# Hand-synchronised raw-engine version of a full block: layernorm, 16-head causal attention over head pairs, projection, int4-plus-LoRA gate with SiLU, residual

A Trainium2 kernel in raw Bass, reviewed for correctness before it was run.

## The reference

~~~python
import numpy as np
import jax
import jax.numpy as jnp
def _softmax(x, axis=-1):
    return jax.nn.softmax(x, axis=axis)
def _gelu(x):
    return jax.nn.gelu(x, approximate=True)
def _silu(x):
    return jax.nn.silu(x)
def _sigmoid(x):
    return jax.nn.sigmoid(x)
def _layernorm(x, axis=-1, eps=1e-05):
    m = jnp.mean(x, axis=axis, keepdims=True)
    v = jnp.var(x, axis=axis, keepdims=True)
    return (x - m) / jnp.sqrt(v + eps)
def _scatter_add(tgt, idx, src, axis=0):
    return tgt.at[idx].add(src)
def _segment_sum(src, seg, n):
    return jax.ops.segment_sum(src, seg, n)
kernel_name = 'mk_recurrent_d1_jaxref_r8_bbd420'
def setup_inputs(seed: int=0):
    np.random.seed(seed)
    _w = jnp.asarray
    def _L0_attn_setup():
        import jax, jax.numpy as jnp
        import numpy as np
        B, S, E, H, Dh = (2, 256, 128, 16, 64)
        key = jax.random.key(seed)
        ks = jax.random.split(key, 8)
        w = 0.02
        return {'x': jax.random.normal(ks[0], (B, S, E), jnp.float32), 'Wq': jax.random.normal(ks[1], (H, Dh, E), jnp.float32) * w, 'bq': jax.random.normal(ks[2], (H, Dh), jnp.float32) * w, 'Wk': jax.random.normal(ks[3], (H, Dh, E), jnp.float32) * w, 'bk': jax.random.normal(ks[4], (H, Dh), jnp.float32) * w, 'Wv': jax.random.normal(ks[5], (H, Dh, E), jnp.float32) * w, 'bv': jax.random.normal(ks[6], (H, Dh), jnp.float32) * w, 'proj': jax.random.normal(ks[7], (H * Dh, E), jnp.float32) * w}
    _L0_attn_in = _L0_attn_setup()
    def _L0_ffn_setup():
        import jax, jax.numpy as jnp
        import numpy as np
        INT4_QMAX = 7.0
        def simulate_quantize_int4(w):
            scale = jnp.max(jnp.abs(w)) / INT4_QMAX
            q = jnp.clip(jnp.round(w / scale), -8.0, 7.0)
            return q * scale
        key = jax.random.key(seed)
        k_x, k_w, k_bias, k_a, k_b = jax.random.split(key, 5)
        d_in, features, rank = (128, 128, 16)
        x = jax.random.normal(k_x, (4, 1024, d_in), dtype=jnp.float32)
        kernel = jax.random.normal(k_w, (d_in, features), dtype=jnp.float32)
        bias = jax.random.normal(k_bias, (features,), dtype=jnp.float32)
        a = jax.random.normal(k_a, (d_in, rank), dtype=jnp.float32) * (1.0 / np.sqrt(d_in))
        b = jax.random.normal(k_b, (rank, features), dtype=jnp.float32) * 0.01
        return {'x': x, 'kernel': kernel, 'bias': bias, 'a': a, 'b': b}
    _L0_ffn_in = _L0_ffn_setup()
    _d = {'L0_attn_x': _L0_attn_in['x'], 'L0_attn_Wq': _L0_attn_in['Wq'], 'L0_attn_bq': _L0_attn_in['bq'], 'L0_attn_Wk': _L0_attn_in['Wk'], 'L0_attn_bk': _L0_attn_in['bk'], 'L0_attn_Wv': _L0_attn_in['Wv'], 'L0_attn_bv': _L0_attn_in['bv'], 'L0_attn_proj': _L0_attn_in['proj'], 'L0_ffn_kernel': _L0_ffn_in['kernel'], 'L0_ffn_bias': _L0_ffn_in['bias'], 'L0_ffn_a': _L0_ffn_in['a'], 'L0_ffn_b': _L0_ffn_in['b']}
    _x0 = _d['L0_attn_x']
    _d['L0_attn_x'] = jax.random.normal(jax.random.fold_in(jax.random.key(seed), 1), (4, 1024, 128), dtype=_x0.dtype)
    del _x0
    return _d
def reference(L0_attn_x, L0_attn_Wq, L0_attn_bq, L0_attn_Wk, L0_attn_bk, L0_attn_Wv, L0_attn_bv, L0_attn_proj, L0_ffn_kernel, L0_ffn_bias, L0_ffn_a, L0_ffn_b):
    def _L0_attn_ref(x, Wq, bq, Wk, bk, Wv, bv, proj):
        import jax, jax.numpy as jnp
        import numpy as np
        B, S, E, H, Dh = (2, 256, 128, 16, 64)
        b, s, e = x.shape
        h, dh, _ = Wq.shape
        scale = jnp.sqrt(jnp.asarray(dh, x.dtype))
        q = jnp.einsum('bse,hde->bhsd', x, Wq) + bq[None, :, None, :]
        k = jnp.einsum('bse,hde->bhsd', x, Wk) + bk[None, :, None, :]
        v = jnp.einsum('bse,hde->bhsd', x, Wv) + bv[None, :, None, :]
        causal = jnp.triu(jnp.ones((s, s), bool), 1)
        scores = jnp.einsum('bhsd,bhtd->bhst', q, k) / scale
        scores = jnp.where(causal[None, None], -jnp.inf, scores)
        att = jax.nn.softmax(scores, axis=-1) / scale
        z = jnp.einsum('bhst,bhtd->bhsd', att, v)
        z = z.reshape(b, s, h * dh)
        return z @ proj
    def _L0_ffn_ref(x, kernel, bias, a, b):
        import jax, jax.numpy as jnp
        import numpy as np
        INT4_QMAX = 7.0
        def simulate_quantize_int4(w):
            scale = jnp.max(jnp.abs(w)) / INT4_QMAX
            q = jnp.clip(jnp.round(w / scale), -8.0, 7.0)
            return q * scale
        w = simulate_quantize_int4(kernel)
        y = jnp.einsum('bsd,df->bsf', x, w) + bias
        lora = jnp.einsum('bsr,rf->bsf', jnp.einsum('bsd,dr->bsr', x, a), b)
        return y + lora
    x = L0_attn_x
    xn = _layernorm(x, axis=-1)
    s = _L0_attn_ref(xn, L0_attn_Wq, L0_attn_bq, L0_attn_Wk, L0_attn_bk, L0_attn_Wv, L0_attn_bv, L0_attn_proj)
    g = _silu(_L0_ffn_ref(xn, L0_ffn_kernel, L0_ffn_bias, L0_ffn_a, L0_ffn_b))
    x = x + s * g
    return x
_drawn_inputs = setup_inputs
def setup_inputs(seed=0):
    import zlib
    import numpy as np
    out = dict(_drawn_inputs(seed))
    spreads = {}
    factors = {'L0_attn_Wq': 8.0,
     'L0_attn_bq': 8.0,
     'L0_attn_Wk': 8.0,
     'L0_attn_bk': 8.0,
     'L0_attn_Wv': 4.568,
     'L0_attn_bv': 4.16,
     'L0_attn_proj': 3.116,
     'L0_ffn_kernel': 3.774,
     'L0_ffn_bias': 8.0,
     'L0_ffn_a': 8.0,
     'L0_ffn_b': 8.0}
    for name, (base, spread) in spreads.items():
        noise = np.random.default_rng([zlib.crc32(name.encode()), seed]).standard_normal(out[name].shape)
        drawn = base * np.exp(spread * noise) if base else spread * noise
        out[name] = jnp.asarray(drawn.astype(out[name].dtype))
    for name, factor in factors.items():
        out[name] = (out[name] * factor).astype(out[name].dtype)
    return out
~~~

## The kernel

A first version; none has passed the check yet.

The kernel splits the work into 32 units (8 head pairs by 4 batches). It software-pipelines them over all five engines from one shared list of items, with unit 0 peeled, seven trips of a four-unit loop, and three units plus a tail unrolled. Scores are formed transposed in float32r with hi/lo splits, and the negated row maximum rides along as a 65th contraction row, so exp needs no per-query bias. P·V takes even and odd queries separately, so that the reference's reshape without a transpose becomes a plain 128×128 transpose. The int4-rounded kernel and the LoRA product are merged once into a single gate weight.

~~~python
import concourse.bass as bass
from concourse import mybir
from contextlib import ExitStack
F32 = mybir.dt.float32
F32R = mybir.dt.float32r
ALU = mybir.AluOpType
ACT = mybir.ActivationFunctionType
AX = mybir.AxisListType
P = 128
B, S, E = 4, 1024, 128
H, D = 16, 64
HP = H // 2
T = S // P
HALF = 4 * P
R = 16
EPS = 1e-5
SCALE = float(D) ** 0.5
QMAX, QMIN = 7.0, -8.0
ROUND = 1.5 * 2.0 ** 23
LOW = -3.0e38
PIECES = [[(0, 0, 4)], [(1, 1, 3), (3, 3, 1)], [(2, 2, 2)],
          [(0, 4, 4)], [(1, 4, 4)], [(2, 4, 4)], [(3, 4, 4)], [(4, 4, 4)], [(5, 5, 3), (7, 7, 1)], [(6, 6, 2)]]
NPC = len(PIECES)
FIRST_OF, LAST_OF = {0: 0, 1: 3}, {0: 2, 1: 9}
MASKED = [k for k in range(NPC) if any(j == s for j, s, _ in PIECES[k])]
MAXES = [(i, 0, P * (i + 1), True) for i in range(4)]
for _i in range(4, T):
    MAXES += [(_i, 0, HALF, False), (_i, HALF, P * (_i - 3), True)]
NMX = len(MAXES)
LAG = 2
SLOTS = 4
UNITS = B * HP
BODY = range(1, 1 + B)
LOOPS = (UNITS - 1) // B
REST = range(1 + B * LOOPS, UNITS)
def unit_items(u):
    items = []
    for k in range(2 * NPC):
        items.append(("score", u, k))
        if k >= LAG:
            items.append(("pv", u, k - LAG))
        elif u:
            items.append(("pv", u - 1, 2 * NPC + k - LAG))
        if k == 1:
            items.append(("maxT", u, 1))
        if k == 3 and u:
            items.append(("zT", u - 1, 1))
        if k == 6 and u:
            items.append(("proj", u - 1, 0))
        if k == 16:
            items.append(("zT", u, 0))
        if u % B == 0 and k == 9:
            items.append(("gate", u, 0))
        if u % B == 1 and k == 2:
            items.append(("gateT", u - 1, 0))
        if u + 1 < UNITS:
            if k < 4:
                items.append(("qk", u + 1, k))
            if k in (4, 5):
                items.append(("v", u + 1, k - 4))
            if 7 <= k < 19:
                items += [("max", u + 1, n) for n in range(2 * (k - 7), 2 * (k - 6))]
            if k == 14:
                items.append(("maxT", u + 1, 0))
        if u % B == 2 and u + 2 < UNITS and k in (8, 10):
            items.append(("w", u + 2, (k - 8) // 2))
    return items
PRE = [("w", 0, 0), ("w", 0, 1)] + [("qk", 0, n) for n in range(4)] + [("v", 0, 0), ("v", 0, 1)]
PRE += [("max", 0, n) for n in range(2 * NMX)] + [("maxT", 0, 0)]
TAIL = [("pv", UNITS - 1, 2 * NPC - 2), ("pv", UNITS - 1, 2 * NPC - 1), ("zT", UNITS - 1, 1), ("proj", UNITS - 1, 0)]
TURN_KINDS = ("qk", "v", "maxT", "zT", "proj", "w", "gate", "gateT")
TURNS = [x for x in PRE + [y for u in range(UNITS) for y in unit_items(u)] + TAIL if x[0] in TURN_KINDS]
LOOP_TURN = TURNS.index(next(x for x in unit_items(1) if x[0] in TURN_KINDS))
PERIOD = sum(x[0] in TURN_KINDS for u in BODY for x in unit_items(u))
assert PERIOD % 2 == 0
PER_PAIR = ("w", "gate", "gateT")
def attention_kernel(nc, x, Wq, bq, Wk, bk, Wv, bv, proj, kern, bias, lora_a, lora_b, out):
    x_t = x.rearrange("b (t p) e -> p (b t) e", p=P)
    w_rows = [w.rearrange("h d e -> (h d) e") for w in (Wq, Wk, Wv)]
    b_cols = [w.rearrange("h d -> d h") for w in (bq, bk)]
    bv_row = bv.rearrange("h d -> (h d)").rearrange("(a n) -> a n", a=1)
    ctx = ExitStack()
    with ctx:
        def sb(name, shape, dt=F32):
            return ctx.enter_context(nc.sbuf_tensor(name, shape, dt))
        x_sb = sb("x_sb", [P, B * T, E])
        xn = sb("xn", [P, B * T, E])
        gate_sb = sb("gate_sb", [P, B, E])
        out_sb = sb("out_sb", [P, 2, E])
        xT_hi = sb("xT_hi", [P, B * S], F32R)
        xT_lo = sb("xT_lo", [P, B * S], F32R)
        w_nat = sb("w_nat", [P, 3, E])
        wT_hi = sb("wT_hi", [P, 3 * P], F32R)
        wT_lo = sb("wT_lo", [P, 3 * P], F32R)
        b_all = sb("b_all", [D, 2, H])
        b_act = sb("b_act", [D, 2, 2])
        b_dve = sb("b_dve", [D, 2, 2])
        bv_all = sb("bv_all", [P, H * D])
        bv_cur = sb("bv_cur", [P, P])
        pj = sb("pj", [P, HP * E])
        QA = sb("QA", [P, 2, 2, S], F32R)
        KA = sb("KA", [P, 2, 2, S], F32R)
        QB = sb("QB", [D + 1, 2, 2, S], F32R)
        KB = sb("KB", [D + 1, 2, 2, S], F32R)
        V = sb("V", [P, 2, T, 2, D + 1])
        probs = sb("probs", [P, SLOTS, HALF])
        z = sb("z", [P, 4, 2, P])
        zT = sb("zT", [P, 8, 2, D])
        mx = sb("mx", [P, 2, 12])
        neg_max = sb("neg_max", [T, 2, P], F32R)
        rden = sb("rden", [P, 2, 4])
        causal = sb("causal", [P, HALF])
        ident = sb("ident", [P, P])
        gw_hi = sb("gw_hi", [P, P], F32R)
        gw_lo = sb("gw_lo", [P, P], F32R)
        g_bias = sb("g_bias", [P, 1])[:, :]
        g_exp = sb("g_exp", [P, HALF])
        g_den = sb("g_den", [P, HALF])
        gT = sb("gT", [P, HALF])
        stats = probs[:, 0, 0:B * T * 6].rearrange("p (t k) -> p t k", k=6)
        mv = probs[:, 1, 0:B * T * 2].rearrange("p (t k) -> p t k", k=2)
        kw = probs[:, 2, 0:P]
        kw_q = probs[:, 2, P:2 * P]
        kw_sum = probs[:, 2, 2 * P:3 * P]
        la = z[:, 0, 0, 0:R]
        laT = z[0:R, 0, 1, :]
        lb = z[0:R, 1, 0, :]
        kmax = z[:, 1, 1, 0:8]
        minus_half = z[:, 2, 0, 0:T]
        ones_row = z[0:1, 2, 1, :]
        kmax_row = z[0:1, 3, 0, 0:8]
        bank = [ctx.enter_context(nc.psum_tensor(f"bank{i}", [P, HALF], F32)) for i in range(8)]
        score_ps, max_ps, z_ps, turn_ps = bank[0:2], bank[2:4], bank[4:6], bank[6:8]
        count = {}
        def sem(name, per, pair=False, weight=1, lead=0):
            count[name] = (ctx.enter_context(nc.semaphore(name)), per, pair, weight, lead)
            return name
        scores_ready = sem("scores_ready", 2 * NPC)
        probs_used = sem("probs_used", 2 * NPC)
        maxes_ready = sem("maxes_ready", 2 * NMX)
        turns = dict(qk=4, v=2, maxT=2, zT=2, proj=1, w=2, gate=1, gateT=1)
        turn_ready = {k: sem(f"{k}_ready", n, pair=k in PER_PAIR) for k, n in turns.items()}
        probs_ready = sem("probs_ready", 2 * NPC)
        hi_ready = sem("hi_ready", 4 * 2)
        zT_copied = sem("zT_copied", 2)
        w_hi_ready = sem("w_hi_ready", 2, pair=True)
        g_abs_ready = sem("g_abs_ready", 1, pair=True)
        g_exp_ready = sem("g_exp_ready", 1, pair=True)
        gate_stored = sem("gate_stored", 1, pair=True)
        lo_ready = sem("lo_ready", 4)
        v_stored = sem("v_stored", 2)
        maxes_used = sem("maxes_used", 2 * NMX)
        mx_ready = sem("mx_ready", 2)
        neg_max_ready = sem("neg_max_ready", 2)
        rden_ready = sem("rden_ready", 4)
        z_stored = sem("z_stored", 4)
        gated = sem("gated", 1, lead=1)
        out_ready = sem("out_ready", 1)
        w_lo_ready = sem("w_lo_ready", 2, pair=True)
        g_steps = sem("g_steps", 5, pair=True)
        gT_ready = sem("gT_ready", 1, pair=True)
        masked_ready = sem("masked_ready", 2 * len(MASKED))
        qA_filled = sem("qA_filled", 1, weight=16)
        kB_filled = sem("kB_filled", 1, weight=16)
        max_row = [sem(f"max_row{h}", 1, weight=16) for h in range(2)]
        w_loaded = sem("w_loaded", 3, pair=True, weight=16)
        out_written = sem("out_written", 1, weight=16, lead=2)
        def inc(ins, name):
            ins.then_inc(count[name][0], count[name][3])
        def wait(eng, name, hp, u, n):
            s, per, pair, weight, lead = count[name]
            fixed = ((u // B if pair else u) * per + n + lead) * weight
            if isinstance(hp, int):
                assert hp == 0
                if fixed > 0:
                    eng.wait_ge(s, fixed)
            else:
                assert fixed > 0, (name, u, n)
                eng.wait_ge(s, hp * ((1 if pair else B) * per * weight) + fixed)
        def freed(turn):
            kind, u, n = turn
            name = {"qk": lo_ready, "v": v_stored, "maxT": neg_max_ready, "zT": zT_copied, "proj": gated,
                    "w": w_lo_ready, "gate": g_steps, "gateT": gate_stored}[kind]
            return name, u, n + 1
        def turn_bank(turn):
            return turn_ps[(TURNS.index(turn) - LOOP_TURN) % 2]
        def run(eng, item):
            for x in PRE + unit_items(0):
                item(0, *x)
            with eng.Fori(0, LOOPS) as hp:
                for u in BODY:
                    for x in unit_items(u):
                        item(hp, *x)
            for u in REST:
                for x in unit_items(u):
                    item(0, *x)
            for x in TAIL:
                item(0, *x)
        s_x = [ctx.enter_context(nc.semaphore(f"x_loaded{b}")) for b in range(B)]
        names = ("consts_loaded", "pj_loaded", "gw_loaded", "ident_zero", "ident_ready", "causal_ready", "ones_ready", "pow_ready", "var_eps_done",
                 "fixed_ready", "stats_done", "mv_done", "rstd_done", "xn_done", "xnT_ready", "xT_hi_ready",
                 "xT_lo_ready", "kmax_ready", "kmaxT_ready", "kmax_row_ready", "kmax_all_ready",
                 "laT_ready", "laT_copied", "ab_ready", "gw_step", "gw_ready", "max_seen", "probs_seen",)
        s = {n: ctx.enter_context(nc.semaphore(n)) for n in names}
        block = ctx.enter_context(nc.Block())
        @block.sync
        def _(sp):
            sp.dma_start(x_sb[:, 0:T, :], x_t[:, 0:T, :]).then_inc(s_x[0], 16)
            sp.dma_start(b_all[:, 0, :], b_cols[0], allow_slow_non_contiguous=True).then_inc(s["consts_loaded"], 16)
            sp.dma_start(b_all[:, 1, :], b_cols[1], allow_slow_non_contiguous=True).then_inc(s["consts_loaded"], 16)
            sp.dma_start(bv_all[:, :], bv_row.partition_broadcast(P)).then_inc(s["consts_loaded"], 16)
            for b in range(1, B):
                sp.dma_start(x_sb[:, b * T:(b + 1) * T, :], x_t[:, b * T:(b + 1) * T, :]).then_inc(s_x[b], 16)
            sp.dma_start(pj[:, :].rearrange("p (c e) -> p c e", e=E), proj.rearrange("(c p) e -> p c e", p=P)).then_inc(s["pj_loaded"], 16)
            def item(hp, kind, u, n):
                par = u % 2
                if (kind, n) == ("qk", 1):
                    wait(sp, hi_ready, hp, u, 4)
                    inc(sp.dma_start(QA[D:P, par, :, :].bitcast(F32), QA[0:D, par, :, :].bitcast(F32)), qA_filled)
                elif (kind, n) == ("qk", 3):
                    wait(sp, hi_ready, hp, u, 8)
                    inc(sp.dma_start(KB[0:D, par, :, :].bitcast(F32), KA[0:D, par, :, :].bitcast(F32)), kB_filled)
                elif kind == "maxT":
                    wait(sp, neg_max_ready, hp, u, n + 1)
                    inc(sp.dma_start(QB[D:D + 1, par, n, :].bitcast(F32), neg_max[:, n, :].bitcast(F32)), max_row[n])
                elif kind == "proj":
                    wait(sp, out_ready, hp, u, 1)
                    wait(sp, out_written, hp, u, 0)
                    inc(sp.dma_start(out[u % B, bass.ds((hp + u // B) * P, P), :], out_sb[:, par, :]), out_written)
            sp.sem_inc(count[out_written][0], 2 * 16)
            run(sp, item)
            wait(sp, out_written, 0, UNITS, 0)
        @block.gpsimd
        def _(pool):
            def load_pair(pair):
                for i, w in enumerate(w_rows):
                    inc(pool.dma_start(w_nat[:, i, :], w[bass.ds(pair * P, P), :]), w_loaded)
            load_pair(0)
            pool.dma_start(kw, kern).then_inc(s["gw_loaded"], 16)
            pool.dma_start(la, lora_a).then_inc(s["gw_loaded"], 16)
            pool.dma_start(lb, lora_b).then_inc(s["gw_loaded"], 16)
            pool.dma_start(g_bias, bias.rearrange("(p a) -> p a", a=1)).then_inc(s["gw_loaded"], 16)
            pool.memset(minus_half, -0.5).then_inc(s["pow_ready"], 1)
            pool.memset(ident[:, :], 0.0).then_inc(s["ident_zero"], 1)
            pool.memset(causal[:, :], 0.0).then_inc(s["ident_zero"], 1)
            pool.wait_ge(s["ident_zero"], 2)
            pool.affine_select(out=ident[:, :], in_=ident[:, :], compare_op=ALU.not_equal, fill=1.0, base=0,
                               pattern=[[-1, P]], channel_multiplier=1).then_inc(s["ident_ready"], 1)
            pool.affine_select(out=causal[:, HALF - P:HALF], in_=causal[:, HALF - P:HALF], compare_op=ALU.is_ge,
                               fill=LOW, base=0, pattern=[[-1, P]], channel_multiplier=1).then_inc(s["causal_ready"], 1)
            pool.memset(ones_row, 1.0).then_inc(s["ones_ready"], 1)
            for par in range(2):
                pool.memset(V[:, par, :, :, D:D + 1], SCALE).then_inc(s["fixed_ready"], 1)
            pool.wait_ge(s["pow_ready"], 1)
            for b in range(B):
                var = mv[:, b * T:(b + 1) * T, 1]
                pool.wait_ge(s["var_eps_done"], b + 1)
                pool.tensor_tensor(out=var, in0=var, in1=minus_half, op=ALU.pow).then_inc(s["rstd_done"], 1)
            def item(hp, kind, u, n):
                if kind == "w" and n == 1:
                    wait(pool, turn_ready["w"], hp, u, 2)
                    load_pair((hp + u // B + 1) % HP)
                elif kind == "score" and n % NPC in MASKED:
                    segments = PIECES[n % NPC]
                    slot = probs[:, n % SLOTS, :].rearrange("p (t n) -> p t n", n=P)
                    diag = slot[:, 0::3, :] if len(segments) == 2 else slot[:, 0:1, :]
                    wait(pool, probs_ready, hp, u, n + 1)
                    pool.sem_inc(s["probs_seen"], 1)
                    inc(pool.affine_select(out=diag, in_=diag, compare_op=ALU.is_ge, fill=0.0, base=0,
                                           pattern=[[0, len(segments)], [1, P]], channel_multiplier=-1), masked_ready)
            run(pool, item)
            wait(pool, w_loaded, 0, UNITS, 3)
        @block.scalar
        def _(act):
            for n in range(2 * B):
                act.wait_ge(s["xnT_ready"], n + 1)
                nc.scalar.activation(xT_hi[:, n * HALF:(n + 1) * HALF], bank[n][:, :], ACT.Copy
                                     ).then_inc(s["xT_hi_ready"], 1)
            act.wait_ge(s["consts_loaded"], 48)
            act.wait_ge(s["gw_loaded"], 64)
            def item(hp, kind, u, n):
                turn, par = (kind, u, n), u % 2
                if kind == "score":
                    wait(act, scores_ready, hp, u, n + 1)
                    wait(act, probs_used, hp, u, n + 1 - SLOTS)
                    cols = P * sum(w for _, _, w in PIECES[n % NPC])
                    inc(nc.scalar.activation(probs[:, n % SLOTS, 0:cols], score_ps[n % 2][:, 0:cols], ACT.Exp,
                                             scale=1.0 / SCALE), probs_ready)
                elif kind == "qk":
                    which, half = n // 2, n % 2
                    wait(act, turn_ready[kind], hp, u, n + 1)
                    if u % B == 0 and n == 0:
                        wait(act, w_hi_ready, hp, u, 2)
                    for h in range(2):
                        dst = (QA, KA)[which][0:D, par, h, half * HALF:(half + 1) * HALF]
                        inc(nc.scalar.activation(dst, turn_bank(turn)[h * D:(h + 1) * D, :], ACT.Identity,
                                                 bias=b_act[:, which, h:h + 1]), hi_ready)
                elif kind == "zT":
                    wait(act, turn_ready[kind], hp, u, n + 1)
                    if n == 0:
                        wait(act, turn_ready["proj"], hp, u, 0)
                    for tp in range(2):
                        row = (2 * n + tp) * 16
                        src = turn_bank(turn)[:, tp * 2 * P:(tp + 1) * 2 * P].rearrange("p (h a c) -> p c h a", h=2, c=8)
                        ins = nc.scalar.copy(zT[:, :, :, row:row + 16], src)
                    inc(ins, zT_copied)
                elif kind == "w":
                    wait(act, turn_ready[kind], hp, u, n + 1)
                    cols = slice(0, 2 * P) if n == 0 else slice(2 * P, 3 * P)
                    if n == 0:
                        wait(act, hi_ready, hp, u, 0)
                        nc.scalar.copy(b_act[:, :, :], b_all[:, :, bass.ds((hp + u // B) * 2, 2)])
                    inc(nc.scalar.activation(wT_hi[:, cols], turn_bank(turn)[:, 0:cols.stop - cols.start], ACT.Copy),
                        w_hi_ready)
                elif kind == "gate":
                    wait(act, turn_ready[kind], hp, u, 1)
                    wait(act, gT_ready, hp, u, 0)
                    inc(nc.scalar.activation(g_exp[:, :], turn_bank(turn)[:, :], ACT.Abs, bias=g_bias), g_abs_ready)
                    wait(act, g_abs_ready, hp, u, 1)
                    inc(nc.scalar.activation(g_exp[:, :], g_exp[:, :], ACT.Exp, scale=-1.0), g_exp_ready)
                elif kind == "gateT":
                    wait(act, turn_ready[kind], hp, u, 1)
                    wait(act, gated, hp, u, 0)
                    inc(nc.scalar.copy(gate_sb[:, :, :], turn_bank(turn)[:, :].rearrange("p (t e) -> p t e", t=4)),
                        gate_stored)
            run(act, item)
        @block.vector
        def _(dve):
            dve.sem_inc(count[gated][0], 1)
            for b in range(B):
                dve.wait_ge(s_x[b], 16)
                for t in range(b * T, (b + 1) * T):
                    nc.vector.bn_stats(stats[:, t, :], x_sb[:, t, :]).then_inc(s["stats_done"], 1)
                for t in range(b * T, (b + 1) * T):
                    dve.wait_ge(s["stats_done"], t + 1)
                    nc.vector.bn_aggr(mv[:, t, :], stats[:, t, :]).then_inc(s["mv_done"], 1)
                dve.wait_ge(s["mv_done"], (b + 1) * T)
                nc.vector.tensor_scalar(mv[:, b * T:(b + 1) * T, 1], mv[:, b * T:(b + 1) * T, 1], EPS, None,
                                        ALU.add).then_inc(s["var_eps_done"], 1)
                dve.wait_ge(s["rstd_done"], b + 1)
                for t in range(b * T, (b + 1) * T):
                    nc.vector.tensor_scalar(xn[:, t, :], x_sb[:, t, :], mv[:, t, 0:1], mv[:, t, 1:2],
                                            ALU.subtract, ALU.mult).then_inc(s["xn_done"], 1)
            for n in range(2 * B):
                cols = slice(n * HALF, (n + 1) * HALF)
                dve.wait_ge(s["xT_hi_ready"], n + 1)
                nc.vector.tensor_tensor(out=xT_lo[:, cols], in0=bank[n][:, :], in1=xT_hi[:, cols].bitcast(F32),
                                        op=ALU.subtract).then_inc(s["xT_lo_ready"], 1)
            step = [0]
            def then(ins):
                step[0] += 1
                ins.then_inc(s["gw_step"], 1)
                dve.wait_ge(s["gw_step"], step[0])
            dve.wait_ge(s["gw_loaded"], 64)
            nc.vector.tensor_reduce(kmax[:, 0:1], kw, AX.X, ALU.max, apply_absolute_value=True
                                    ).then_inc(s["kmax_ready"], 1)
            dve.wait_ge(s["kmaxT_ready"], 1)
            nc.vector.reduce_max(kmax_row[0:1, 0:1], bank[0][0:1, 0:P], AX.X).then_inc(s["kmax_row_ready"], 1)
            dve.wait_ge(s["laT_ready"], 1)
            nc.vector.tensor_copy(laT, bank[2][0:R, 0:P]).then_inc(s["laT_copied"], 1)
            dve.wait_ge(s["kmax_all_ready"], 1)
            then(nc.vector.tensor_scalar(kmax[:, 1:2], bank[1][:, 0:1], 1.0 / QMAX, None, ALU.mult))
            then(nc.vector.reciprocal(kmax[:, 2:3], kmax[:, 1:2]))
            then(nc.vector.tensor_scalar(kw_q, kw, kmax[:, 2:3], None, ALU.mult))
            then(nc.vector.tensor_scalar(kw_q, kw_q, ROUND, -ROUND, ALU.add, ALU.add))
            then(nc.vector.tensor_scalar(kw_q, kw_q, QMIN, QMAX, ALU.max, ALU.min))
            dve.wait_ge(s["ab_ready"], 1)
            then(nc.vector.scalar_tensor_tensor(out=kw_sum, in0=kw_q, scalar=kmax[:, 1:2], in1=bank[3][:, 0:P],
                                                op0=ALU.mult, op1=ALU.add))
            then(nc.vector.tensor_copy(gw_hi[:, :], kw_sum))
            nc.vector.tensor_tensor(out=gw_lo[:, :], in0=kw_sum, in1=gw_hi[:, :].bitcast(F32), op=ALU.subtract
                                    ).then_inc(s["gw_ready"], 1)
            for par in range(2):
                nc.vector.memset(KB[D:D + 1, par, :, :].bitcast(F32), 1.0).then_inc(s["fixed_ready"], 1)
            dve.wait_ge(s["causal_ready"], 1)
            dve.wait_ge(s["fixed_ready"], 4)
            def row_max(hp, u, n):
                h, (i, _, keys, diagonal) = n // NMX, MAXES[n % NMX]
                col = i if diagonal else T + i - 4
                ps = max_ps[n % 2][:, 0:keys]
                if n % NMX == 0:
                    wait(dve, turn_ready["maxT"], hp, u, h + 1 - 2)
                wait(dve, maxes_ready, hp, u, n + 1)
                if diagonal:
                    dve.sem_inc(s["max_seen"], 1)
                    ins = nc.vector.tensor_tensor_reduce(out=ps, in0=ps, in1=causal[:, HALF - keys:HALF], scale=1.0,
                                                         scalar=LOW, op0=ALU.add, op1=ALU.max,
                                                         accum_out=mx[:, h, col:col + 1])
                else:
                    ins = nc.vector.reduce_max(mx[:, h, col:col + 1], ps, AX.X)
                inc(ins, maxes_used)
                if n % NMX == NMX - 1:
                    wait(dve, maxes_used, hp, u, n + 1)
                    inc(nc.vector.tensor_tensor(out=mx[:, h, 4:8], in0=mx[:, h, 4:8], in1=mx[:, h, 8:12], op=ALU.max),
                        mx_ready)
            def store_z(hp, u, h, half):
                ps = z_ps[half][:, 0:4 * (D + 1)].rearrange("p (t c) -> p t c", t=4)
                n = h * 2 + half + 1
                wait(dve, probs_used, hp, u, h * NPC + LAST_OF[half] + 1)
                inc(nc.vector.reciprocal(rden[:, half, :], ps[:, :, D]), rden_ready)
                if h == 0:
                    wait(dve, turn_ready["zT"], hp, u, half + 1 - 2)
                wait(dve, rden_ready, hp, u, n)
                for tp in range(2):
                    ins = nc.vector.tensor_tensor(
                        out=z[:, 2 * half + tp, h, :].rearrange("p (c d) -> p c d", c=2),
                        in0=ps[:, 2 * tp:2 * tp + 2, 0:D],
                        in1=rden[:, half, 2 * tp:2 * tp + 2].unsqueeze(2).to_broadcast([P, 2, D]), op=ALU.mult)
                inc(ins, z_stored)
            def item(hp, kind, u, n):
                turn, par = (kind, u, n), u % 2
                if kind == "pv" and n % NPC in (LAST_OF[0], LAST_OF[1]):
                    store_z(hp, u, n // NPC, int(n % NPC == LAST_OF[1]))
                elif kind == "max":
                    row_max(hp, u, n)
                elif kind == "qk":
                    which, half = n // 2, n % 2
                    cols = slice(half * HALF, (half + 1) * HALF)
                    wait(dve, hi_ready, hp, u, 2 * (n + 1))
                    if u % B == 0 and n == 0:
                        wait(dve, w_lo_ready, hp, u, 2)
                    for h in range(2):
                        hi = (QA, KA)[which][0:D, par, h, cols]
                        lo = (QB[0:D, par, h, cols], KA[D:P, par, h, cols])[which]
                        ins = nc.vector.scalar_tensor_tensor(out=lo, in0=turn_bank(turn)[h * D:(h + 1) * D, :],
                                                             scalar=b_dve[:, which, h:h + 1], in1=hi.bitcast(F32),
                                                             op0=ALU.add, op1=ALU.subtract)
                    inc(ins, lo_ready)
                elif kind == "v":
                    wait(dve, turn_ready[kind], hp, u, n + 1)
                    dst = V[:, par, 4 * n:4 * n + 4, :, 0:D]
                    inc(nc.vector.tensor_tensor(
                        out=dst, in0=turn_bank(turn)[:, :].rearrange("p (t h d) -> p t h d", t=4, h=2),
                        in1=bv_cur[:, :].rearrange("p (h d) -> p h d", h=2).unsqueeze(1).to_broadcast([P, 4, 2, D]),
                        op=ALU.add), v_stored)
                elif kind == "maxT":
                    wait(dve, turn_ready[kind], hp, u, n + 1)
                    wait(dve, max_row[n], hp, u, 0)
                    inc(nc.vector.tensor_scalar(neg_max[:, n, :], turn_bank(turn)[0:T, 0:P], -1.0, None, ALU.mult),
                        neg_max_ready)
                elif kind == "proj":
                    wait(dve, turn_ready[kind], hp, u, 1)
                    wait(dve, gate_stored, hp, u, 1)
                    wait(dve, out_written, hp, u, -1)
                    inc(nc.vector.tensor_tensor(out=out_sb[:, par, :], in0=turn_bank(turn)[:, 0:E],
                                                in1=gate_sb[:, u % B, :], op=ALU.mult), gated)
                    wait(dve, gated, hp, u, 1)
                    inc(nc.vector.tensor_tensor(out=out_sb[:, par, :], in0=out_sb[:, par, :],
                                                in1=x_sb[:, bass.ds(u % B * T + hp + u // B, 1), :], op=ALU.add),
                        out_ready)
                elif kind == "w":
                    cols = slice(0, 2 * P) if n == 0 else slice(2 * P, 3 * P)
                    pair = hp + u // B
                    if n == 0:
                        wait(dve, v_stored, hp, u - 1, 2)
                        nc.vector.tensor_copy(b_dve[:, :, :], b_all[:, :, bass.ds(pair * 2, 2)])
                        nc.vector.tensor_copy(bv_cur[:, :], bv_all[:, bass.ds(pair * P, P)])
                    wait(dve, w_hi_ready, hp, u, n + 1)
                    inc(nc.vector.tensor_tensor(out=wT_lo[:, cols], in0=turn_bank(turn)[:, 0:cols.stop - cols.start],
                                                in1=wT_hi[:, cols].bitcast(F32), op=ALU.subtract), w_lo_ready)
                elif kind == "gate":
                    wait(dve, g_exp_ready, hp, u, 1)
                    wait(dve, turn_ready["gateT"], hp, u, 0)
                    inc(nc.vector.tensor_scalar(gT[:, :], turn_bank(turn)[:, :], g_bias, None, ALU.add), g_steps)
                    inc(nc.vector.tensor_scalar(g_den[:, :], g_exp[:, :], 1.0, None, ALU.add), g_steps)
                    wait(dve, g_steps, hp, u, 2)
                    inc(nc.vector.scalar_tensor_tensor(out=g_exp[:, :], in0=gT[:, :], scalar=0.0, in1=g_exp[:, :],
                                                       op0=ALU.is_ge, op1=ALU.max), g_steps)
                    inc(nc.vector.reciprocal(g_den[:, :], g_den[:, :]), g_steps)
                    wait(dve, g_steps, hp, u, 4)
                    inc(nc.vector.tensor_tensor(out=gT[:, :], in0=gT[:, :], in1=g_exp[:, :], op=ALU.mult), g_steps)
                    wait(dve, g_steps, hp, u, 5)
                    inc(nc.vector.tensor_tensor(out=gT[:, :], in0=gT[:, :], in1=g_den[:, :], op=ALU.mult), gT_ready)
            dve.wait_ge(s["consts_loaded"], 48)
            run(dve, item)
        @block.tensor
        def _(pe):
            mm = nc.tensor.matmul
            pe.wait_ge(s["ident_ready"], 1)
            for n in range(2 * B):
                pe.wait_ge(s["xn_done"], (n + 1) * 4)
                for i in range(4):
                    last = nc.tensor.transpose(bank[n][:, i * P:(i + 1) * P], xn[:, n * 4 + i, :], ident[:, :])
                last.then_inc(s["xnT_ready"], 1)
            pe.wait_ge(s["xT_lo_ready"], 1)
            pe.wait_ge(s["kmax_ready"], 1)
            nc.tensor.transpose(bank[0][0:1, 0:P], kmax[:, 0:1], ident[:, :]).then_inc(s["kmaxT_ready"], 1)
            pe.wait_ge(s["xT_lo_ready"], 3)
            nc.tensor.transpose(bank[2][0:R, 0:P], la, ident[:, :]).then_inc(s["laT_ready"], 1)
            pe.wait_ge(s["kmax_row_ready"], 1)
            pe.wait_ge(s["ones_ready"], 1)
            mm(bank[1][:, 0:1], ones_row, kmax_row[0:1, 0:1], start=True, stop=True).then_inc(s["kmax_all_ready"], 1)
            pe.wait_ge(s["laT_copied"], 1)
            pe.wait_ge(s["xT_lo_ready"], 4)
            mm(bank[3][:, 0:P], laT, lb, start=True, stop=True).then_inc(s["ab_ready"], 1)
            pe.wait_ge(s["xT_lo_ready"], 2 * B)
            pe.wait_ge(s["gw_ready"], 1)
            pe.wait_ge(s["fixed_ready"], 4)
            pe.wait_ge(s["pj_loaded"], 16)
            def three(out, w_hi, w_lo, m_hi, m_lo, **kw):
                mm(out, w_hi, m_hi, start=True, stop=False, **kw)
                mm(out, w_hi, m_lo, start=False, stop=False, **kw)
                return mm(out, w_lo, m_hi, start=False, stop=True, **kw)
            def item(hp, kind, u, n):
                turn, b, par = (kind, u, n), u % B, u % 2
                if kind == "score":
                    h, k = n // NPC, n % NPC
                    ps = score_ps[n % 2]
                    if k == 0:
                        wait(pe, max_row[h], hp, u, 1)
                        if h == 0:
                            wait(pe, kB_filled, hp, u, 1)
                    wait(pe, probs_ready, hp, u, n + 1 - 2)
                    at = 0
                    for j, s0, w in PIECES[k]:
                        keys, queries = slice(j * P, (j + 1) * P), slice(s0 * P, (s0 + w) * P)
                        dst = ps[:, at:at + w * P]
                        mm(dst, KA[:, par, h, keys], QA[:, par, h, queries], start=True, stop=False)
                        last = mm(dst, KB[:, par, h, keys], QB[:, par, h, queries], start=False, stop=True)
                        at += w * P
                    inc(last, scores_ready)
                elif kind == "pv":
                    h, k = n // NPC, n % NPC
                    half = int(k >= FIRST_OF[1])
                    first = k == FIRST_OF[half]
                    if n == 0:
                        wait(pe, v_stored, hp, u, 2)
                    if first:
                        wait(pe, z_stored, hp, u, h * 2 + half + 1 - 2)
                    if k in MASKED:
                        wait(pe, masked_ready, hp, u, h * len(MASKED) + MASKED.index(k) + 1)
                    else:
                        wait(pe, probs_ready, hp, u, n + 1)
                    at = 0
                    for j, s0, w in PIECES[k]:
                        i = s0
                        while i < s0 + w:
                            alone = i % 2
                            width = (1 if alone else 2) * P
                            for odd in range(2):
                                c = (i // 2 % 2 * 2 + odd) * (D + 1)
                                dst = z_ps[half][D if alone else 0:P, c:c + D + 1]
                                last = mm(dst, probs[:, n % SLOTS, at + odd:at + width:2], V[:, par, j, h, :],
                                          start=first, stop=j == i or j == i + 1, skip_group_check=True)
                                first = False
                            at += width
                            i += 1 if alone else 2
                    inc(last, probs_used)
                elif kind == "max":
                    h, (i, key0, keys, _) = n // NMX, MAXES[n % NMX]
                    if n == 0:
                        wait(pe, lo_ready, hp, u, 4)
                        wait(pe, qA_filled, hp, u, 1)
                    wait(pe, maxes_used, hp, u, n + 1 - 2)
                    inc(mm(max_ps[n % 2][:, 0:keys], QA[:, par, h, i * P:(i + 1) * P],
                           KA[:, par, h, key0:key0 + keys], start=True, stop=True), maxes_ready)
                else:
                    if TURNS.index(turn) >= 2:
                        name, before, at = freed(TURNS[TURNS.index(turn) - 2])
                        wait(pe, name, hp, before, at)
                    ps = turn_bank(turn)
                    if kind == "qk":
                        which, half = n // 2, n % 2
                        if b == 0 and n == 0:
                            wait(pe, w_lo_ready, hp, u, 2)
                        col0 = b * S + half * HALF
                        w = slice(which * P, (which + 1) * P)
                        last = three(ps[:, :], wT_hi[:, w], wT_lo[:, w], xT_hi[:, col0:col0 + HALF],
                                     xT_lo[:, col0:col0 + HALF])
                    elif kind == "v":
                        for i in range(4):
                            tok = b * S + (4 * n + i) * P
                            last = three(ps[:, i * P:(i + 1) * P], xT_hi[:, tok:tok + P], xT_lo[:, tok:tok + P],
                                         wT_hi[:, 2 * P:3 * P], wT_lo[:, 2 * P:3 * P])
                    elif kind == "maxT":
                        wait(pe, mx_ready, hp, u, n + 1)
                        last = nc.tensor.transpose(ps[0:T, 0:P], mx[:, n, 0:T], ident[:, :])
                    elif kind == "zT":
                        wait(pe, z_stored, hp, u, 2 + n + 1)
                        for tp in range(2):
                            for h in range(2):
                                c = (tp * 2 + h) * P
                                last = nc.tensor.transpose(ps[:, c:c + P], z[:, 2 * n + tp, h, :], ident[:, :])
                    elif kind == "proj":
                        wait(pe, zT_copied, hp, u, 2)
                        for c in range(8):
                            last = mm(ps[:, 0:E], zT[:, c, :, :].rearrange("p h a -> p (h a)"),
                                      pj[:, c * E:(c + 1) * E], start=c == 0, stop=c == 7)
                    elif kind == "w":
                        if n == 0:
                            wait(pe, w_loaded, hp, u, 3)
                        for i in (0, 1) if n == 0 else (2,):
                            c = (i % 2) * P
                            last = nc.tensor.transpose(ps[:, c:c + P], w_nat[:, i, :], ident[:, :])
                    elif kind == "gate":
                        rows = bass.ds((hp + u // B) * P, P)
                        last = three(ps[:, :], gw_hi[:, :], gw_lo[:, :],
                                     xT_hi[:, :].rearrange("p (b s) -> p b s", b=B)[:, :, rows],
                                     xT_lo[:, :].rearrange("p (b s) -> p b s", b=B)[:, :, rows])
                    elif kind == "gateT":
                        wait(pe, gT_ready, hp, u, 1)
                        for i in range(4):
                            last = nc.tensor.transpose(ps[:, i * P:(i + 1) * P], gT[:, i * P:(i + 1) * P], ident[:, :])
                    inc(last, turn_ready[kind])
            run(pe, item)
_INS = ["L0_attn_x", "L0_attn_Wq", "L0_attn_bq", "L0_attn_Wk", "L0_attn_bk", "L0_attn_Wv", "L0_attn_bv",
        "L0_attn_proj", "L0_ffn_kernel", "L0_ffn_bias", "L0_ffn_a", "L0_ffn_b"]
def kernel(**inputs):
    import numpy as _np
    import concourse.bacc as _bacc
    from concourse import mybir as _mybir
    from concourse.bass_utils import run_bass_kernel_spmd as _run
    nc = _bacc.Bacc("TRN2", target_bir_lowering=False, num_devices=1)
    arrays, args = {}, []
    for name in _INS:
        a = _np.ascontiguousarray(inputs[name])
        arrays[f"in_{name}_dram"] = a
        args.append(nc.dram_tensor(f"in_{name}_dram", a.shape, _mybir.dt.from_np(a.dtype), kind="ExternalInput").ap())
    args.append(nc.dram_tensor("out_dram", (B, S, E), _mybir.dt.float32, kind="ExternalOutput").ap())
    attention_kernel(nc, *args)
    r = _run(nc, [arrays], core_ids=[0])
    return r.results[0]["out_dram"]
~~~

## The check

The check is the build for the chip, then a run in the instruction-level simulator with its race detector on. The run must end, and the outputs must be finite and agree with the reference within bounds. The ways it can end:

A. it passes
B. a data race: two accesses to the same memory (SBUF, PSUM or DRAM) that nothing orders, a PSUM bank conflict among them
C. a semaphore race: a wait that different increments can meet, or an increment or clear that is not ordered with a wait and can change what the wait sees
D. deadlock or hang: instructions wait on each other for ever, whether the build finds the cycle, the simulator stops, or the run times out
E. NaN or inf turns up in an output or on the way
F. wrong values: finite, but they differ from the reference by more than the check allows
G. a read of memory that was never written or still holds another tile's data, or an access out of bounds
H. the build refuses the kernel: no space, an operand or instruction that the hardware rules do not allow, or a check of the builder such as low-precision accumulation
I. the chip stops the program with an error

## The review, before the run

**PSUM.** Banks are split 0-1 scores, 2-3 maxes, 4-5 z, 6-7 turns.
- Turns: PE waits on `freed(TURNS[TURNS.index(turn) - 2])`, which names the last reader each time. For qk this is `lo_ready`, and DVE reads only after both ACT reads (`hi_ready ... 2 * (n + 1)`). For gate it is the first `g_steps`, which follows ACT's Abs through `g_exp_ready`.
- Units 1 to 4 hold 12+13+11+12 = 48 turns, so bank parity repeats each trip. The two turns before the loop, `maxT(1,0)` and `zT(0,0)`, have the same form as those that end unit 4.
- z: `first` waits for `h * 2 + half + 1 - 2` stores, which is the previous use of that half.
- Written bits: the first P·V matmul of a half covers all 128 partitions and clears the bank. The other column groups then overwrite, and later pieces accumulate, including those at partitions 64-127. This agrees with the Trainium skill's PSUM page.
- Two-segment score pieces run one closed group after another. The second start clears bits, not data.

**Counts.**
- In the loop every `fixed` is positive. Among the tightest are `gated` at u=0 (lead 1), `out_written` at u=0, n=-1 ((0-1+2)·16 = 16), and `proj` at u=1 (1).
- `w_loaded`: nine loads of three give 27·16, which is the final pool wait. Every wait asks for the total of all loads issued.
- `out_written`: SP waits for every earlier store, so one is in flight, and DVE's threshold cannot be met early.
- `g_steps` gets five increments per pair. `masked_ready` gets 12 per unit, matching six masked pieces per head.
- `max_row` has one semaphore per head. `qA_filled` and `kB_filled` are each consumed by PE before the next fill can start.

**Reuse.**
- Q/K buffers alternate by `u % 2`. ACT rewrites a parity only after a qk turn that PE issues behind all scores of unit u-2.
- V(u+1) is written at k=4, after `pv(u-1,19)` at k=1.
- `probs` has four slots and 20 % 4 = 0. ACT waits `n + 1 - SLOTS`.
- `mx`, `neg_max`, `z`, `zT`, `gT`, `g_exp` and `gate_sb` each wait on their last reader.
- Same-engine reads after writes have self-waits. `b_act` uses `w_hi_ready` 2, `b_dve` and `bv_cur` use `w_lo_ready` 2, and `rden`, `mx` and the gate chain have their own.
- Setup views aliased onto `z` and `probs` are finished before `gw_ready`, which PE awaits.

**Deadlock.** All engines walk one list. Each wait names an earlier item, or the same item in the order PE, ACT, DVE, SP. The setup chain kmax, transpose, row max, broadcast and LoRA product is acyclic.

**Indices.**
- Query 256·(i//2)+2m+odd lands on partition m, giving c = m % 8 and a = 16·(i//2)+m//8. That matches `"p (h a c) -> p c h a"` and `proj`'s `(c p)` rows.
- The pieces cover all 36 causal tile pairs. `slot[:, 0::3, :]` hits both diagonal blocks.
- `V`'s constant 8 supplies the second division by scale.

**Numerics.** Score/8 has a spread near 3.3, so masked entries stay finite after exp and are then replaced by selection. Rounding with 1.5·2^23 is half-to-even. Multiplying by a reciprocal can flip only a near-exact tie.

**Space.** About 183 KB per partition, below the 208 KiB the skill's SBUF page leaves usable. About 69 semaphores.

**Least trust.** Builder acceptance is the weakest point:
- the `[8,128]` to `[1,1024]` DMA from `neg_max` into `QB[D:D+1, par, n, :]`
- a `[P,1,E]` operand beside `[P,E]` in the residual add
- a 3-D moving operand for a 2-D gate output
- `% HP` on a loop register
- `ALU.pow` on the pool engine
- float32r operands filled through `.bitcast(F32)` by DMA and memset

The SP copies have equal F32 dtypes on both sides, so the skill's DMA rule that casts need the GpSimd queue is respected. SBUF inputs of the two-tensor DVE operations start on the same partition, including the pointer scalar. None of these forms contradicts a known rule, though not all can be closed by a line.

Chances: A 0.62, B 0.07, C 0.03, D 0.03, E 0.01, F 0.05, G 0.03, H 0.15, I 0.01.

Forecast: A.

## The result

The version passed the check.

## Why

The pass covers the build, the race detector and the values together. No earlier try and no run with a part left out is shown, so what follows is read from the code. None of the altered versions described below was run.

**Turn banks 6 and 7.** From the third turn on, PE takes a bank after waiting on what `name, before, at = freed(TURNS[TURNS.index(turn) - 2])` names. Bank choice is fixed when the loop body is written, so it is right on every trip only if the body holds an even number of turns. Units 1 to 4 hold 12, 13, 11 and 12, which is 48, and `assert PERIOD % 2 == 0` guards this. With an odd count, the parity would be wrong from the second trip on.

**The z banks.** Every matmul carries `start=first`, but `first` is true only for the first matmul of a half, and that one writes all 128 partitions because both halves open with an even query tile. That clears the bits of the whole bank. Later column groups overwrite, and later pieces add. A start on every column group's first matmul would clear the bits of groups already begun, and their next piece would replace the partial sum: finite, wrong values. Reuse of a half waits on `z_stored`, two stores back.

**Weight replacement.** `wT_hi`, `wT_lo`, `b_act`, `b_dve` and `bv_cur` have one copy each. The `w` items for unit u+2 sit at `k in (8, 10)` of a unit with `u % B == 2`. The last `qk` and `v` of the old pair sit at k up to 5 of that same unit. ACT's `wait(act, hi_ready, hp, u, 0)` and DVE's `wait(dve, v_stored, hp, u - 1, 2)` therefore name increments from earlier items. Put before those items, the same waits would ask an engine for its own later increment, and it would hang.

**Waits inside the loop.** Each must be positive at trip 0. `gated` at u=0 gives 0 + lead 1 = 1. `out_written` at u=0, n=-1 gives (0 - 1 + 2) * 16 = 16. Without the two leads, `assert fixed > 0` would stop the build. The up-front `sem_inc` calls on DVE and SP pay for them.

**DMA semaphores.** `wait(sp, out_written, hp, u, 0)` lets only one store be in flight, so DVE's count cannot be met by a younger store. `qA_filled`, `kB_filled` and each `max_row` are consumed before the next fill starts. The three loads behind `w_loaded` are waited for only as a total.

**Row maximum.** The `max` matmuls use `QA` and `KA` only, so they leave out the q_lo term. This does no harm, because the same shift reaches numerator and denominator through the constant column of `V`. That column holds `SCALE`, which also supplies the second division. Masked probabilities are replaced with `fill=0.0` after exp. By the input scales, score/8 has a spread near 3.3, so exp stays finite there.

**Builder forms.** The `[T, P]` to one-row DMA, the residual's `bass.ds(..., 1)` operand, the three-dimensional moving operand of the gate, `% HP` on a loop register, `ALU.pow` on the pool engine and the float32r bitcasts were all accepted.

**Not settled.** The margin to the check's bounds is not printed. Nothing shows which waits are strictly needed, or what `max_seen` and `probs_seen`, which nothing waits on, are for.

## On a chip

A simulator pass leaves open whether a chip rounds float32r operands as the simulator does; the hi/lo splits such as `xT_lo` lean on that rounding, and nothing shown states it. Bank ordering looks sound from the code, since every PSUM bank passes between engines through a semaphore. Accuracy margin and speed on a chip rest on nothing shown.

## The review in hindsight

The forecast was right. The steps that support it best are ones checked against the code: "12+13+11+12 = 48 turns, so bank parity repeats each trip", the tightest in-loop waits, and the written bits of the z banks. The first two are also guarded by asserts at build; a mistake in the third would give wrong values without an error of its own.

The deadlock paragraph is thinner than the rest. "Each wait names an earlier item, or the same item in the order PE, ACT, DVE, SP" leaves the pool engine out, although `masked_ready` stands between ACT and PE for six pieces per head. It also does not walk a place where the order is delicate: the `w` items at k 8 and 10 against the old pair's `qk` and `v` at k 0 to 5. The reuse paragraph checks `b_act`, `b_dve` and `bv_cur` only as reads after writes, not as overwrites of values still in use. The code closes these points.

The review also does not mention that the maxima leave out the q_lo term. The six builder forms were fairly left open and carried the 0.15 on H; the run settled them.

## What to carry to other kernels

When a loop body is written once and run many times, check that every rotating resource returns to its starting position after one trip, and that every in-loop wait is positive on the first trip. For each single-copy buffer, find its last old reader and first new writer in the shared program order, check that a wait orders that writer behind that reader, and check that no engine waits for an increment it makes later itself. Where several accumulation groups are open at once in the same PSUM bank and quadrants, check that no start flag comes after the first matmul while a group is open, that this first matmul covers every quadrant the later ones use, and that the groups use disjoint columns. Groups that are closed one after another, as in the score banks here, may each carry a start.
